# A change to a kernel

A Trainium2 kernel in Tile. Each change is traced through the code before it is run; then its result is given, and at the end why.

## The inputs

From the reference program:

~~~python
kernel_name = 'mk_perceiver_d1_seqx_r4_b6d09a'
~~~

The reference program's inputs, by name, type and shape:

~~~text
x: float32 [1, 128, 512]
ctx_2048: float32 [1, 12544, 512]
L0_xattn_Wq: float32 [512, 2048]
L0_xattn_Wk: float32 [512, 2048]
L0_xattn_Wv: float32 [512, 2048]
L0_xattn_Wo: float32 [2048, 512]
L0_attn_log_decay: float32 [16]
L0_attn_Wq: float32 [512, 512]
L0_attn_Wk: float32 [512, 512]
L0_attn_Wv: float32 [512, 512]
L0_attn_Wo: float32 [512, 512]
L0_attn_Wg1: float32 [512, 32]
L0_attn_Wg2: float32 [32, 512]
L0_attn_norm_w: float32 [512]
L0_ffn_w1: float32 [2048, 512]
L0_ffn_b1: float32 [2048]
L0_ffn_ln_g: float32 [2048]
L0_ffn_ln_b: float32 [2048]
L0_ffn_w2: float32 [512, 2048]
L0_ffn_b2: float32 [512]
~~~

## The kernel

This version passes the check below.

~~~python
from contextlib import ExitStack
import concourse.bass as bass
import concourse.tile as tile
from concourse import bass_isa, mybir
from concourse.masks import make_identity
from concourse._compat import with_exitstack
F32 = mybir.dt.float32
F32R = mybir.dt.float32r
BF16 = mybir.dt.bfloat16
I32 = mybir.dt.int32
AF = mybir.ActivationFunctionType
ALU = mybir.AluOpType
AX = mybir.AxisListType
P = 128
D = 512
NC = D // P
H = 16
HD = 128
LHD = D // H
G = 4
NG = H // G
S = 12544
NP = S // (2 * P)
FF = 2048
NF = FF // P
EPS = 1e-5
MAGIC = 12582912.0
@with_exitstack
def tile_perceiver_layer(
    ctx: ExitStack,
    tc: tile.TileContext,
    x: bass.AP,
    c: bass.AP,
    cT: bass.AP,
    x_wq: bass.AP,
    x_wkT: bass.AP,
    x_wv: bass.AP,
    x_wo: bass.AP,
    log_decay: bass.AP,
    a_wq: bass.AP,
    a_wk: bass.AP,
    a_wv: bass.AP,
    a_wo: bass.AP,
    a_wg1: bass.AP,
    a_wg2: bass.AP,
    a_norm_w: bass.AP,
    w1T: bass.AP,
    b1: bass.AP,
    ln_g: bass.AP,
    ln_b: bass.AP,
    w2T: bass.AP,
    b2: bass.AP,
    out: bass.AP,
):
    nc = tc.nc
    PSUM = bass.MemoryType.PSUM
    const = ctx.enter_context(tc.tile_pool(name="const", bufs=1))
    small = ctx.enter_context(tc.tile_pool(name="small", bufs=8))
    dram = ctx.enter_context(tc.tile_pool(name="dram", bufs=1, space=bass.MemoryType.DRAM))
    x0 = const.tile([P, D], F32, name="x0")
    nc.sync.dma_start(out=x0, in_=x)
    ident = const.tile([P, P], F32, name="ident")
    make_identity(nc, ident)
    def col(name):
        return small.tile([P, 1], F32, tag="col_" + name, name=name)
    def row_rsqrt(src, mult=1.0):
        t = small.tile(list(src.shape), F32, tag="rsq", name="rsq")
        nc.vector.tensor_scalar(t, src, mult, EPS, ALU.mult, ALU.add)
        nc.scalar.activation(t, t, AF.Sqrt)
        r = small.tile(list(src.shape), F32, tag="rsr", name="rsr")
        nc.vector.reciprocal(r, t)
        return r
    def layernorm(dst, src, width):
        n = width // 512
        st = small.tile([P, n, 6], F32, tag="bn", name="bn")
        for i in range(n):
            nc.vector.bn_stats(out=st[:, i, :], in_=src[:, i * 512 : (i + 1) * 512])
        mv = small.tile([P, 2], F32, tag="mv", name="mv")
        nc.vector.bn_aggr(out=mv, in_=st)
        r = row_rsqrt(mv[:, 1:2])
        nc.vector.tensor_scalar(dst, src, mv[:, 0:1], r, ALU.subtract, ALU.mult)
    sc_d = [[dram.tile([P, 2, 1024], F32, name=f"sc{i}_{f}") for f in range(2)] for i in range(NP)]
    mb = [const.tile([P, 1024], F32, name=f"mb{f}") for f in range(2)]
    p1 = ExitStack()
    kqp = p1.enter_context(tc.tile_pool(name="kq", bufs=1))
    kqh = kqp.tile([P, NC, 4, 512], F32R, name="kqh")
    kql = kqp.tile([P, NC, 4, 512], F32R, name="kql")
    ctp = p1.enter_context(tc.tile_pool(name="ct", bufs=2))
    with tc.tile_pool(name="pro", bufs=2) as pro, tc.tile_pool(name="pro1", bufs=1) as pro1, tc.tile_pool(
        name="ps_pro", bufs=2, space=PSUM
    ) as ps_pro:
        wq_g, wk_g = [], []
        for g in range(NG):
            t = pro.tile([P, NC, 512], F32, tag="wq", name="wq")
            nc.sync.dma_start(out=t, in_=x_wq[:, g * 512 : (g + 1) * 512].rearrange("(c p) e -> p c e", p=P))
            wq_g.append(t)
            t = pro.tile([P, G, D], F32, tag="wk", name="wk")
            nc.sync.dma_start(out=t, in_=x_wkT[g * 512 : (g + 1) * 512, :].rearrange("(h p) d -> p h d", p=P))
            wk_g.append(t)
        xn = pro1.tile([P, D], F32, name="xn")
        layernorm(xn, x0, D)
        xnT = pro1.tile([P, NC, P], F32, name="xnT")
        pt = ps_pro.tile([P, NC, P], F32, tag="t", name="pt")
        for i in range(NC):
            nc.tensor.transpose(pt[:, i, :], xn[:, i * P : (i + 1) * P], ident)
        nc.vector.tensor_copy(xnT, pt)
        def project_q(g):
            pq = ps_pro.tile([P, G, P], F32, tag="q", name="pq")
            for j in range(G):
                for cc in range(NC):
                    nc.tensor.matmul(
                        pq[:, j, :],
                        lhsT=wq_g[g][:, cc, j * HD : (j + 1) * HD],
                        rhs=xnT[:, cc, :],
                        start=(cc == 0),
                        stop=(cc == NC - 1),
                    )
            qT = pro.tile([P, G, P], F32, tag="qT", name="qT")
            nc.scalar.mul(qT, pq, HD**-0.5)
            return qT
        def project_k(g, qT):
            for cc in range(NC):
                pk = ps_pro.tile([P, G, P], F32, tag="k", name="pk")
                for j in range(G):
                    nc.tensor.matmul(
                        pk[:, j, :],
                        lhsT=wk_g[g][:, j, cc * P : (cc + 1) * P],
                        rhs=qT[:, j, :],
                        start=True,
                        stop=True,
                    )
                hi = kqh[:, cc, g, :]
                nc.scalar.copy(hi, pk.rearrange("p a b -> p (a b)"))
                nc.vector.tensor_tensor(kql[:, cc, g, :], pk.rearrange("p a b -> p (a b)"), hi, ALU.subtract)
        qT = project_q(0)
        for g in range(NG):
            nxt = project_q(g + 1) if g + 1 < NG else None
            project_k(g, qT)
            qT = nxt
    sop = p1.enter_context(tc.tile_pool(name="so", bufs=3))
    mxp = p1.enter_context(tc.tile_pool(name="mx", bufs=1))
    mx = [mxp.tile([P, 1024], F32, name=f"mx{f}") for f in range(2)]
    def load_ct(i):
        raw = ctp.tile([P, 2, NC, P], F32, tag="ctr", name="ctr")
        nc.sync.dma_start(out=raw, in_=cT[i])
        hi = ctp.tile([P, 2, NC, P], F32R, tag="cth", name="cth")
        lo = ctp.tile([P, 2, NC, P], F32R, tag="ctl", name="ctl")
        nc.scalar.copy(hi, raw)
        nc.vector.tensor_tensor(lo, raw, hi, ALU.subtract)
        return hi, lo
    with tc.tile_pool(name="ps_s", bufs=4, space=PSUM) as ps_s:
        def scores(i, f, hi, lo):
            so = sop.tile([P, 2, 1024], F32, tag="so", name="so")
            for j in range(2):
                ps = ps_s.tile([P, 2, 512], F32, tag="s", name="ps")
                for b in range(2):
                    g = 2 * f + b
                    n = 0
                    for cc in range(NC):
                        for lt, rt in ((lo, kqh), (hi, kql), (hi, kqh)):
                            nc.tensor.matmul(
                                ps[:, b, :], lhsT=lt[:, j, cc, :], rhs=rt[:, cc, g, :], start=(n == 0), stop=(n == 11)
                            )
                            n += 1
                nc.scalar.copy(so[:, j, :], ps.rearrange("p a b -> p (a b)"))
            if i == 0:
                nc.vector.tensor_tensor(mx[f], so[:, 0, :], so[:, 1, :], ALU.max)
            else:
                for j in range(2):
                    nc.vector.tensor_tensor(mx[f], mx[f], so[:, j, :], ALU.max)
            nc.sync.dma_start(out=sc_d[i][f], in_=so)
        cur = load_ct(0)
        for i in range(NP):
            nxt = load_ct(i + 1) if i + 1 < NP else None
            for f in range(2):
                scores(i, f, *cur)
                if i == NP - 1:
                    nc.gpsimd.partition_all_reduce(mb[f], mx[f], P, bass_isa.ReduceOp.max)
            cur = nxt
    p1.close()
    keep = ExitStack()
    keepp = keep.enter_context(tc.tile_pool(name="keep", bufs=1, side="right"))
    uT = [keepp.tile([P, NC, 1024], F32, name=f"uT{f}") for f in range(2)]
    lsum = [keepp.tile([P, 1024], F32, name=f"lsum{f}") for f in range(2)]
    rl = [keepp.tile([P, 1024], F32, name=f"rl{f}") for f in range(2)]
    with tc.tile_pool(name="sin", bufs=3) as sinp, tc.tile_pool(name="pr", bufs=2) as prp, tc.tile_pool(
        name="cn", bufs=2
    ) as cnp, tc.tile_pool(name="ps_u", bufs=1, space=PSUM) as ps_u:
        def load_pair(i, f):
            si = sinp.tile([P, 2, 1024], F32, tag="si", name="si")
            nc.sync.dma_start(out=si, in_=sc_d[i][f])
            raw = cnp.tile([P, 2, D], F32, tag="cr", name="cr")
            nc.sync.dma_start(out=raw, in_=c[i])
            hi = cnp.tile([P, 2, D], F32R, tag="ch", name="ch")
            lo = cnp.tile([P, 2, D], F32R, tag="cl", name="cl")
            nc.scalar.copy(hi, raw)
            nc.vector.tensor_tensor(lo, raw, hi, ALU.subtract)
            return si, hi, lo
        def soften(si, j, f):
            s = si[:, j, :]
            nc.vector.tensor_tensor(s, s, mb[f], ALU.subtract)
            pr = prp.tile([P, 1024], F32, tag="p", name="pr")
            nc.scalar.activation(pr, s, AF.Exp)
            ph = prp.tile([P, 1024], F32R, tag="ph", name="ph")
            nc.scalar.copy(ph, pr)
            return pr, ph
        def split(pr, ph, f, first):
            pl = prp.tile([P, 1024], F32R, tag="pl", name="pl")
            nc.vector.tensor_tensor(pl, pr, ph, ALU.subtract)
            if first:
                nc.vector.tensor_copy(lsum[f], pr)
            else:
                nc.vector.tensor_tensor(lsum[f], lsum[f], pr, ALU.add)
            return pl
        def weigh(pu, j, ch, cl, ph, pl, first, last):
            for b in range(2):
                for cc in range(NC):
                    n = 0
                    cs = slice(cc * P, (cc + 1) * P)
                    bs = slice(b * 512, (b + 1) * 512)
                    for lt, rt in ((cl, ph), (ch, pl), (ch, ph)):
                        nc.tensor.matmul(
                            pu[b][cc],
                            lhsT=lt[:, j, cs],
                            rhs=rt[:, bs],
                            start=(first and n == 0),
                            stop=(last and n == 2),
                        )
                        n += 1
        steps = [(f, i, j) for f in range(2) for i in range(NP) for j in range(2)]
        pairs, soft, pus = {}, {}, {}
        def start(k):
            f, i, j = steps[k]
            if j == 0:
                for n in (0, 1):
                    if k + 2 * n < len(steps):
                        f2, i2, _ = steps[k + 2 * n]
                        if (f2, i2) not in pairs:
                            pairs[f2, i2] = load_pair(i2, f2)
            soft[k] = soften(pairs[f, i][0], j, f)
        start(0)
        for k, (f, i, j) in enumerate(steps):
            if k + 1 < len(steps):
                start(k + 1)
            first, last = i == 0 and j == 0, i == NP - 1 and j == 1
            pr, ph = soft.pop(k)
            pl = split(pr, ph, f, first)
            if first:
                pus[f] = [[ps_u.tile([P, 512], F32, name=f"pu{b}_{cc}") for cc in range(NC)] for b in range(2)]
            weigh(pus[f], j, pairs[f, i][1], pairs[f, i][2], ph, pl, first, last)
            if last:
                for b in range(2):
                    for cc in range(NC):
                        dst = uT[f][:, cc, b * 512 : (b + 1) * 512]
                        if cc % 2 == 0:
                            nc.vector.tensor_copy(dst, pus[f][b][cc])
                        else:
                            nc.scalar.copy(dst, pus[f][b][cc])
                nc.gpsimd.partition_all_reduce(rl[f], lsum[f], P, bass_isa.ReduceOp.add)
                nc.vector.reciprocal(rl[f], rl[f])
    wpool = ctx.enter_context(tc.tile_pool(name="w", bufs=4))
    x1 = const.tile([P, D], F32, name="x1")
    ps_s = ctx.enter_context(tc.tile_pool(name="ps_o", bufs=1, space=PSUM))
    ps_t = ctx.enter_context(tc.tile_pool(name="ps_t", bufs=2, space=PSUM))
    ps_v = ctx.enter_context(tc.tile_pool(name="ps_v", bufs=2, space=PSUM))
    ps_m = ctx.enter_context(tc.tile_pool(name="ps_m", bufs=2, space=PSUM))
    def by_cols(w, g):
        t = wpool.tile([P, NC, 512], F32, tag="w", name="w")
        nc.sync.dma_start(out=t, in_=w[:, g * 512 : (g + 1) * 512].rearrange("(c p) e -> p c e", p=P))
        return t
    def by_rows(w, g):
        t = wpool.tile([P, 4, D], F32, tag="w", name="w")
        nc.sync.dma_start(out=t, in_=w[g * 512 : (g + 1) * 512, :].rearrange("(h p) d -> p h d", p=P))
        return t
    def transpose_into(dst, src, n):
        for i0 in range(0, n, 4):
            k = min(4, n - i0)
            pt = ps_t.tile([P, 4, P], F32, tag="t", name="pt")
            for i in range(k):
                nc.tensor.transpose(pt[:, i, :], src[:, (i0 + i) * P : (i0 + i + 1) * P], ident)
            if (i0 // 4) % 2 == 0:
                nc.vector.tensor_copy(dst[:, i0 : i0 + k, :], pt[:, :k, :])
            else:
                nc.scalar.copy(dst[:, i0 : i0 + k, :], pt[:, :k, :])
    po = ps_s.tile([P, 2, 512], F32, tag="s", name="po")
    with tc.tile_pool(name="heads", bufs=2) as heads:
        cTs = {}
        def values(g):
            f, b = g // 2, g % 2
            wv = by_cols(x_wv, g)
            pc = ps_m.tile([P, G, P], F32, tag="m", name="pc")
            for j in range(G):
                for cc in range(NC):
                    nc.tensor.matmul(
                        pc[:, j, :],
                        lhsT=wv[:, cc, j * HD : (j + 1) * HD],
                        rhs=uT[f][:, cc, b * 512 + j * P : b * 512 + (j + 1) * P],
                        start=(cc == 0),
                        stop=(cc == NC - 1),
                    )
            cTs[g] = heads.tile([P, G, P], F32, tag="cT", name="cTg")
            nc.vector.tensor_tensor(
                cTs[g].rearrange("p a b -> p (a b)"), pc.rearrange("p a b -> p (a b)"),
                rl[f][:, b * 512 : (b + 1) * 512], ALU.mult,
            )
        def outs(g):
            wo = by_rows(x_wo, g)
            for j in range(G):
                h = g * G + j
                nc.tensor.matmul(po[:, 0, :], lhsT=cTs[g][:, j, :], rhs=wo[:, j, :], start=(h == 0), stop=(h == H - 1))
        for g in range(NG + 1):
            if g < NG:
                values(g)
            if g > 0:
                outs(g - 1)
    nc.vector.tensor_tensor(x1, po[:, 0, :], x0, ALU.add)
    keep.close()
    post = ctx.enter_context(tc.tile_pool(name="post", bufs=1))
    a_w = [by_rows(w, 0) for w in (a_wq, a_wk, a_wv, a_wo)]
    wg1 = post.tile([P, NC, P], F32, name="wg1")
    nc.gpsimd.memset(wg1, 0.0)
    nc.sync.dma_start(out=wg1[:, :, :LHD], in_=a_wg1.rearrange("(c p) k -> p c k", p=P))
    wg2 = post.tile([P, D], F32, name="wg2")
    nc.gpsimd.memset(wg2, 0.0)
    nc.sync.dma_start(out=wg2[:LHD, :], in_=a_wg2)
    ld = post.tile([P, H], F32, name="ld")
    nc.sync.dma_start(out=ld, in_=log_decay.partition_broadcast(P))
    w1 = [post.tile([P, FF], F32, name=f"w1_{i}") for i in range(NC)]
    for i in range(NC):
        nc.sync.dma_start(out=w1[i], in_=w1T[i * P : (i + 1) * P, :])
    w2 = [post.tile([P, 4, D], F32, name=f"w2_{i}") for i in range(4)]
    for i in range(4):
        nc.sync.dma_start(out=w2[i], in_=w2T[i * 512 : (i + 1) * 512, :].rearrange("(f p) d -> p f d", p=P))
    rows = {}
    rpool = ctx.enter_context(tc.tile_pool(name="rows", bufs=1))
    for name, ap, n in (("nw", a_norm_w, D), ("b2", b2, D), ("b1", b1, FF), ("lg", ln_g, FF), ("lb", ln_b, FF)):
        rows[name] = rpool.tile([P, n], F32, name="row_" + name)
        nc.sync.dma_start(out=rows[name], in_=ap.partition_broadcast(P))
    di = post.tile([P, P], I32, name="di")
    nc.gpsimd.iota(di, pattern=[[1, P]], base=0, channel_multiplier=-1)
    df = post.tile([P, P], F32, name="df")
    nc.vector.tensor_copy(df, di)
    nc.vector.tensor_scalar_max(df, df, 0.0)
    decay = post.tile([P, H, P], F32, tag="decay_h", name="decay")
    for h in range(H):
        nc.scalar.activation(decay[:, h, :], df, AF.Exp, scale=ld[:, h : h + 1])
    nc.gpsimd.affine_select(
        out=decay, in_=decay, pattern=[[0, H], [1, P]], compare_op=ALU.is_ge, fill=0.0, base=0, channel_multiplier=-1
    )
    work = ctx.enter_context(tc.tile_pool(name="work", bufs=1, side="right"))
    ones = post.tile([P, P], F32, name="ones")
    nc.gpsimd.memset(ones, 1.0)
    def weight_quant(tiles, engine, name):
        parts = post.tile([P, 2, 2], F32, name=name + "_parts")
        for i, t in enumerate(tiles):
            nc.vector.tensor_reduce(
                parts[:, i // 2, i % 2 : i % 2 + 1], t, AX.XY if len(t.shape) == 3 else AX.X, ALU.add,
                apply_absolute_value=True,
            )
        part = post.tile([P, 2], F32, name=name + "_part")
        nc.vector.tensor_reduce(part, parts, AX.X, ALU.add)
        pt = ps_v.tile([P, 2], F32, tag="v", name="pt")
        nc.tensor.matmul(pt, lhsT=ones, rhs=part, start=True, stop=True)
        m = post.tile([P, 1], F32, name=name + "_m")
        nc.vector.tensor_reduce(m, pt, AX.X, ALU.add)
        nc.vector.tensor_scalar(m, m, 1.0 / (FF * D), EPS, ALU.mult, ALU.max)
        s = post.tile([P, 1], F32, name=name + "_s")
        nc.vector.reciprocal(s, m)
        for t in tiles:
            engine.tensor_scalar(t, t, s, MAGIC, ALU.mult, ALU.add)
            engine.tensor_scalar(t, t, MAGIC + 1.0, MAGIC - 1.0, ALU.min, ALU.max)
            engine.tensor_scalar(t, t, -MAGIC, 1.0, ALU.add, ALU.mult)
        return m
    m1 = weight_quant(w1, nc.vector, "wq1")
    m2 = weight_quant(w2, nc.gpsimd, "wq2")
    wq, wk, wv, wo = a_w
    xa = work.tile([P, D], F32, tag="xa", name="xa")
    layernorm(xa, x1, D)
    xaT = work.tile([P, NC, P], F32, tag="xaT", name="xaT")
    transpose_into(xaT, xa, NC)
    def project_T(w):
        pp = ps_m.tile([P, NC, P], F32, tag="m", name="pp")
        for e in range(NC):
            for cc in range(NC):
                nc.tensor.matmul(
                    pp[:, e, :],
                    lhsT=w[:, cc, e * P : (e + 1) * P],
                    rhs=xaT[:, cc, :],
                    start=(cc == 0),
                    stop=(cc == NC - 1),
                )
        return pp
    def project(lhsT, w, n):
        pp = ps_v.tile([P, D], F32, tag="v", name="pp")
        for i in range(n):
            nc.tensor.matmul(pp, lhsT=lhsT[:, i, :], rhs=w[:, i, :], start=(i == 0), stop=(i == n - 1))
        return pp
    qd = post.tile([P, NC, 4, P], F32, name="qd")
    nc.gpsimd.memset(qd, 0.0)
    pq = project_T(wq)
    for r in range(4):
        rr = slice(r * LHD, (r + 1) * LHD)
        nc.scalar.activation(qd[rr, :, r, :], pq[rr, :, :], AF.Silu)
    kT = work.tile([P, NC, P], F32, tag="kT", name="kT")
    nc.scalar.activation(kT, project_T(wk), AF.Silu)
    v = work.tile([P, D], F32, tag="v", name="v")
    nc.scalar.activation(v, project(xaT, wv, NC), AF.Silu)
    pg = ps_m.tile([P, P], F32, tag="m", name="pg")
    for cc in range(NC):
        nc.tensor.matmul(pg, lhsT=wg1[:, cc, :], rhs=xaT[:, cc, :], start=(cc == 0), stop=(cc == NC - 1))
    g1T = work.tile([P, P], F32, tag="g1T", name="g1T")
    nc.vector.tensor_copy(g1T, pg)
    pgate = ps_v.tile([P, D], F32, tag="v", name="pgate")
    nc.tensor.matmul(pgate, lhsT=g1T, rhs=wg2, start=True, stop=True)
    gate = work.tile([P, D], F32, tag="gate", name="gate")
    nc.scalar.activation(gate, pgate, AF.Sigmoid)
    po2 = ps_s.tile([P, 2, 512], F32, tag="s", name="po2")
    for e in range(NC):
        psc = ps_m.tile([P, 4, P], F32, tag="m", name="psc")
        nc.tensor.matmul(psc, lhsT=kT[:, e, :], rhs=qd[:, e, :, :], start=True, stop=True)
        sc = work.tile([P, 4, P], F32, tag="sc", name="sc", bufs=2)
        nc.vector.tensor_tensor(sc, psc, decay[:, 4 * e : 4 * e + 4, :], ALU.mult)
        for r in range(4):
            cs = slice((4 * e + r) * LHD, (4 * e + r + 1) * LHD)
            nc.tensor.matmul(po2[:, 0, cs], lhsT=sc[:, r, :], rhs=v[:, cs], start=True, stop=True)
    og = work.tile([P, D], F32, tag="og", name="og")
    nc.vector.tensor_tensor(og, po2[:, 0, :], gate, ALU.mult)
    sq = work.tile([P, D], F32, tag="sq", name="sq")
    nc.vector.tensor_tensor(sq, og, og, ALU.mult)
    ss = small.tile([P, H], F32, tag="ss", name="ss")
    nc.vector.tensor_reduce(ss, sq.rearrange("p (h e) -> p h e", h=H), AX.X, ALU.add)
    rg = row_rsqrt(ss, 1.0 / LHD)
    ogh = og.rearrange("p (h e) -> p h e", h=H)
    nc.vector.tensor_tensor(ogh, ogh, rg.unsqueeze(2).broadcast_to([P, H, LHD]), ALU.mult)
    nc.vector.tensor_tensor(og, og, rows["nw"], ALU.mult)
    ogT = work.tile([P, NC, P], F32, tag="ogT", name="ogT")
    transpose_into(ogT, og, NC)
    x2 = post.tile([P, D], F32, name="x2")
    nc.vector.tensor_tensor(x2, project(ogT, wo, NC), x1, ALU.add)
    def rms_quant(y, width, m, name):
        sq = work.tile([P, width], F32, tag="hT", name="qsq")
        sm = col("sm")
        nc.scalar.activation(sq, y, AF.Square, accum_out=sm)
        r = row_rsqrt(sm, 1.0 / width)
        nc.vector.tensor_scalar_mul(y, y, r)
        am = col("am")
        nc.vector.tensor_reduce(am, y, AX.X, ALU.max, apply_absolute_value=True)
        nc.vector.tensor_scalar_max(am, am, EPS)
        s = col("s")
        nc.vector.reciprocal(s, am)
        nc.vector.tensor_scalar_mul(s, s, 127.0)
        nc.vector.tensor_scalar(y, y, s, MAGIC, ALU.mult, ALU.add)
        nc.vector.tensor_scalar(y, y, MAGIC + 127.0, MAGIC - 128.0, ALU.min, ALU.max)
        nc.vector.tensor_scalar_add(y, y, -MAGIC)
        dq = col("dq")
        nc.vector.tensor_scalar(dq, am, m, 1.0 / 127.0, ALU.mult, ALU.mult)
        return dq
    xf = work.tile([P, D], F32, tag="xa", name="xf")
    layernorm(xf, x2, D)
    dq1 = rms_quant(xf, D, m1, "q1")
    xfT = work.tile([P, NC, P], F32, tag="xaT", name="xfT")
    transpose_into(xfT, xf, NC)
    hb = post.tile([P, FF], F32, tag="decay_h", name="hb")
    for f in range(4):
        fs = slice(f * 512, (f + 1) * 512)
        ph = ps_m.tile([P, 512], F32, tag="m", name="ph")
        for cc in range(NC):
            nc.tensor.matmul(ph, lhsT=xfT[:, cc, :], rhs=w1[cc][:, fs], start=(cc == 0), stop=(cc == NC - 1))
        nc.vector.scalar_tensor_tensor(hb[:, fs], ph, dq1, rows["b1"][:, fs], ALU.mult, ALU.add)
        nc.scalar.activation(hb[:, fs], hb[:, fs], AF.Silu)
        nc.scalar.activation(hb[:, fs], hb[:, fs], AF.Gelu)
    layernorm(hb, hb, FF)
    nc.vector.tensor_tensor(hb, hb, rows["lg"], ALU.mult)
    nc.vector.tensor_tensor(hb, hb, rows["lb"], ALU.add)
    dq2 = rms_quant(hb, FF, m2, "q2")
    hT = work.tile([P, NF, P], F32, tag="hT", name="hT")
    transpose_into(hT, hb, NF)
    py = ps_v.tile([P, D], F32, tag="v", name="py")
    for f in range(NF):
        nc.tensor.matmul(py, lhsT=hT[:, f, :], rhs=w2[f // 4][:, f % 4, :], start=(f == 0), stop=(f == NF - 1))
    y = work.tile([P, D], F32, tag="y", name="y")
    nc.vector.scalar_tensor_tensor(y, py, dq2, rows["b2"], ALU.mult, ALU.add)
    nc.vector.tensor_tensor(y, y, x2, ALU.add)
    nc.sync.dma_start(out=out, in_=y)
def kernel(
    x, ctx_2048, L0_xattn_Wq, L0_xattn_Wk, L0_xattn_Wv, L0_xattn_Wo, L0_attn_log_decay, L0_attn_Wq, L0_attn_Wk,
    L0_attn_Wv, L0_attn_Wo, L0_attn_Wg1, L0_attn_Wg2, L0_attn_norm_w, L0_ffn_w1, L0_ffn_b1, L0_ffn_ln_g,
    L0_ffn_ln_b, L0_ffn_w2, L0_ffn_b2,
):
    import numpy as np
    import concourse.bacc as bacc
    from concourse.bass_utils import run_bass_kernel_spmd
    context = np.asarray(ctx_2048)[0].reshape(NP, P, 2, NC, P)
    given = {
        "x": np.asarray(x)[0],
        "c": context.reshape(NP, P, 2, D),
        "cT": context.transpose(0, 4, 2, 3, 1),
        "x_wq": L0_xattn_Wq,
        "x_wkT": np.asarray(L0_xattn_Wk).T,
        "x_wv": L0_xattn_Wv,
        "x_wo": L0_xattn_Wo,
        "log_decay": L0_attn_log_decay,
        "a_wq": L0_attn_Wq,
        "a_wk": L0_attn_Wk,
        "a_wv": L0_attn_Wv,
        "a_wo": L0_attn_Wo,
        "a_wg1": L0_attn_Wg1,
        "a_wg2": L0_attn_Wg2,
        "a_norm_w": L0_attn_norm_w,
        "w1T": np.asarray(L0_ffn_w1).T,
        "b1": L0_ffn_b1,
        "ln_g": L0_ffn_ln_g,
        "ln_b": L0_ffn_ln_b,
        "w2T": np.asarray(L0_ffn_w2).T,
        "b2": L0_ffn_b2,
    }
    nc = bacc.Bacc("TRN2", target_bir_lowering=False, num_devices=1)
    arrays, args = {}, []
    for name, a in given.items():
        a = np.ascontiguousarray(a)
        arrays[f"in_{name}_dram"] = a
        args.append(nc.dram_tensor(f"in_{name}_dram", a.shape, mybir.dt.from_np(a.dtype), kind="ExternalInput").ap())
    args.append(nc.dram_tensor("out_0_dram", (P, D), F32, kind="ExternalOutput").ap())
    with tile.TileContext(nc) as tc:
        tile_perceiver_layer(tc, *args)
    r = run_bass_kernel_spmd(nc, [arrays], core_ids=[0])
    return r.results[0]["out_0_dram"].reshape(1, P, D)
~~~

## The check

Each version is built for the chip and then run in the instruction-level simulator with its race detector on. The run must end, and the outputs must be finite and agree with the reference within bounds. A version can fail by a data race, a semaphore race, a deadlock, NaN or inf, wrong values, a read of memory that it has not written, or a refusal by the build. The simulator fills memory that was never written with NaN and refuses most reads of bytes that still belong to an earlier tile. Tile gives a tile its slot at its first write; tiles of one tag take their slots in the order in which the code first writes them, while other ready work may be reordered; a deadlock over slots is found when the kernel is built.

## Change 1, to the kernel above

~~~diff
--- before.py
+++ after.py
@@ -59,6 +59,7 @@
     dram = ctx.enter_context(tc.tile_pool(name="dram", bufs=1, space=bass.MemoryType.DRAM))
     x0 = const.tile([P, D], F32, name="x0")
     nc.sync.dma_start(out=x0, in_=x)
+    x1 = const.tile([P, D], F32, name="x1")
     ident = const.tile([P, P], F32, name="ident")
     make_identity(nc, ident)
     def col(name):
@@ -80,186 +81,255 @@
         r = row_rsqrt(mv[:, 1:2])
         nc.vector.tensor_scalar(dst, src, mv[:, 0:1], r, ALU.subtract, ALU.mult)
     sc_d = [[dram.tile([P, 2, 1024], F32, name=f"sc{i}_{f}") for f in range(2)] for i in range(NP)]
-    mb = [const.tile([P, 1024], F32, name=f"mb{f}") for f in range(2)]
-    p1 = ExitStack()
-    kqp = p1.enter_context(tc.tile_pool(name="kq", bufs=1))
-    kqh = kqp.tile([P, NC, 4, 512], F32R, name="kqh")
-    kql = kqp.tile([P, NC, 4, 512], F32R, name="kql")
-    ctp = p1.enter_context(tc.tile_pool(name="ct", bufs=2))
-    with tc.tile_pool(name="pro", bufs=2) as pro, tc.tile_pool(name="pro1", bufs=1) as pro1, tc.tile_pool(
+    S1, S2, S3, S4, A11, A12, A22, A21 = range(8)
+    B11, B21, B22, T1, T2, T3, T4 = range(7)
+    ctp = ctx.enter_context(tc.tile_pool(name="ct", bufs=2))
+    kqx = ExitStack()
+    kqp = kqx.enter_context(tc.tile_pool(name="kq", bufs=1, side="right"))
+    kqh = [[kqp.tile([P, 2, 512], F32R, name=f"kqh{f}_{s}") for s in range(7)] for f in range(2)]
+    kql = [[kqp.tile([P, 2, 512], F32R, name=f"kql{f}_{s}") for s in range(7)] for f in range(2)]
+    def load_ct(i):
+        raw = ctp.tile([P, 8, 2, P], F32, tag="raw", name="ctr", bufs=1)
+        nc.sync.dma_start(out=raw[:, A11:, :, :], in_=cT[i])
+        return raw
+    def split_ct(raw):
+        r = lambda s: raw[:, s, :, :]
+        nc.vector.tensor_tensor(r(S1), r(A21), r(A22), ALU.add)
+        nc.vector.tensor_tensor(r(S3), r(A11), r(A21), ALU.subtract)
+        nc.vector.tensor_tensor(r(S2), r(S1), r(A11), ALU.subtract)
+        nc.vector.tensor_tensor(r(S4), r(A12), r(S2), ALU.subtract)
+        hi = ctp.tile([P, 7, 2, P], F32R, tag="hi", name="cth")
+        lo = ctp.tile([P, 7, 2, P], F32R, tag="lo", name="ctl")
+        nc.scalar.copy(hi, raw[:, :7, :, :])
+        nc.vector.tensor_tensor(lo, raw[:, :7, :, :], hi, ALU.subtract)
+        return hi, lo
+    with tc.tile_pool(name="pro", bufs=3) as pro, tc.tile_pool(name="pro1", bufs=1) as pro1, tc.tile_pool(
         name="ps_pro", bufs=2, space=PSUM
     ) as ps_pro:
-        wq_g, wk_g = [], []
-        for g in range(NG):
-            t = pro.tile([P, NC, 512], F32, tag="wq", name="wq")
-            nc.sync.dma_start(out=t, in_=x_wq[:, g * 512 : (g + 1) * 512].rearrange("(c p) e -> p c e", p=P))
-            wq_g.append(t)
-            t = pro.tile([P, G, D], F32, tag="wk", name="wk")
-            nc.sync.dma_start(out=t, in_=x_wkT[g * 512 : (g + 1) * 512, :].rearrange("(h p) d -> p h d", p=P))
-            wk_g.append(t)
-        xn = pro1.tile([P, D], F32, name="xn")
+        def load_w(h2):
+            hs = slice(h2 * 256, (h2 + 1) * 256)
+            wq = pro.tile([P, NC, 256], F32, tag="wq", name="wq")
+            nc.sync.dma_start(out=wq, in_=x_wq[:, hs].rearrange("(c p) e -> p c e", p=P))
+            wk = pro.tile([P, 2, D], F32, tag="wk", name="wk")
+            nc.sync.dma_start(out=wk, in_=x_wkT[hs, :].rearrange("(h p) d -> p h d", p=P))
+            return wq, wk
+        ws = [load_w(h2) for h2 in range(3)]
+        raw0 = load_ct(0)
+        xn = pro.tile([P, D], F32, tag="qT", name="xn", bufs=2)
         layernorm(xn, x0, D)
         xnT = pro1.tile([P, NC, P], F32, name="xnT")
-        pt = ps_pro.tile([P, NC, P], F32, tag="t", name="pt")
+        pt = ps_pro.tile([P, NC, P], F32, tag="q", name="pt")
         for i in range(NC):
             nc.tensor.transpose(pt[:, i, :], xn[:, i * P : (i + 1) * P], ident)
         nc.vector.tensor_copy(xnT, pt)
-        def project_q(g):
-            pq = ps_pro.tile([P, G, P], F32, tag="q", name="pq")
-            for j in range(G):
+        def project_q(wq):
+            pq = ps_pro.tile([P, 2, P], F32, tag="q", name="pq")
+            for j in range(2):
                 for cc in range(NC):
                     nc.tensor.matmul(
                         pq[:, j, :],
-                        lhsT=wq_g[g][:, cc, j * HD : (j + 1) * HD],
+                        lhsT=wq[:, cc, j * HD : (j + 1) * HD],
                         rhs=xnT[:, cc, :],
                         start=(cc == 0),
                         stop=(cc == NC - 1),
                     )
-            qT = pro.tile([P, G, P], F32, tag="qT", name="qT")
+            qT = pro.tile([P, 2, P], F32, tag="qT", name="qT", bufs=2)
             nc.scalar.mul(qT, pq, HD**-0.5)
             return qT
-        def project_k(g, qT):
+        def project_k(h2, wk, qT, rawb):
+            pk = ps_pro.tile([P, 2, 2, 256], F32, tag="k", name="pk")
             for cc in range(NC):
-                pk = ps_pro.tile([P, G, P], F32, tag="k", name="pk")
-                for j in range(G):
+                for j in range(2):
                     nc.tensor.matmul(
-                        pk[:, j, :],
-                        lhsT=wk_g[g][:, j, cc * P : (cc + 1) * P],
+                        pk[:, cc // 2, cc % 2, j * P : (j + 1) * P],
+                        lhsT=wk[:, j, cc * P : (cc + 1) * P],
                         rhs=qT[:, j, :],
                         start=True,
                         stop=True,
                     )
-                hi = kqh[:, cc, g, :]
-                nc.scalar.copy(hi, pk.rearrange("p a b -> p (a b)"))
-                nc.vector.tensor_tensor(kql[:, cc, g, :], pk.rearrange("p a b -> p (a b)"), hi, ALU.subtract)
-        qT = project_q(0)
-        for g in range(NG):
-            nxt = project_q(g + 1) if g + 1 < NG else None
-            project_k(g, qT)
+            g, o = h2 // 2 % 2, h2 % 2 * 256
+            nc.scalar.copy(rawb[:, :, g, :, o : o + 256], pk)
+        def operands(f, rawb):
+            b11, b12, b21, b22 = (rawb[:, a, b, :, :] for a in range(2) for b in range(2))
+            def put(s, v):
+                hi, lo = kqh[f][s], kql[f][s]
+                nc.scalar.copy(hi, v)
+                nc.vector.tensor_tensor(lo, v, hi, ALU.subtract)
+            put(B11, b11)
+            t1 = pro1.tile([P, 2, 512], F32, tag="t1", name="t1")
+            nc.vector.tensor_tensor(t1, b12, b11, ALU.subtract)
+            t2 = pro1.tile([P, 2, 512], F32, tag="t2", name="t2")
+            nc.vector.tensor_tensor(t2, b22, t1, ALU.subtract)
+            put(T2, t2)
+            nc.vector.tensor_tensor(t2, b21, t2, ALU.subtract)
+            put(T1, t1)
+            nc.vector.tensor_tensor(t1, b22, b12, ALU.subtract)
+            put(T3, t1)
+            put(B21, b21)
+            put(T4, t2)
+            put(B22, b22)
+        qT = project_q(ws[0][0])
+        for h2 in range(8):
+            if h2 + 3 < 8:
+                ws.append(load_w(h2 + 3))
+            nxt = project_q(ws[h2 + 1][0]) if h2 + 1 < 8 else None
+            if h2 % 4 == 0:
+                rawb = pro1.tile([P, 2, 2, 2, 512], F32, tag="rawb", name="rawb")
+            project_k(h2, ws[h2][1], qT, rawb)
             qT = nxt
-    sop = p1.enter_context(tc.tile_pool(name="so", bufs=3))
+            if h2 % 4 == 3:
+                operands(h2 // 4, rawb)
+            if h2 == 3:
+                cur = split_ct(raw0)
+    mbp = ctx.enter_context(tc.tile_pool(name="mb", bufs=1))
+    mb = [mbp.tile([P, 1024], F32, name=f"mb{f}") for f in range(2)]
+    iop = ctx.enter_context(tc.tile_pool(name="io", bufs=3))
+    p1 = ExitStack()
     mxp = p1.enter_context(tc.tile_pool(name="mx", bufs=1))
     mx = [mxp.tile([P, 1024], F32, name=f"mx{f}") for f in range(2)]
-    def load_ct(i):
-        raw = ctp.tile([P, 2, NC, P], F32, tag="ctr", name="ctr")
-        nc.sync.dma_start(out=raw, in_=cT[i])
-        hi = ctp.tile([P, 2, NC, P], F32R, tag="cth", name="cth")
-        lo = ctp.tile([P, 2, NC, P], F32R, tag="ctl", name="ctl")
-        nc.scalar.copy(hi, raw)
-        nc.vector.tensor_tensor(lo, raw, hi, ALU.subtract)
-        return hi, lo
-    with tc.tile_pool(name="ps_s", bufs=4, space=PSUM) as ps_s:
-        def scores(i, f, hi, lo):
-            so = sop.tile([P, 2, 1024], F32, tag="so", name="so")
-            for j in range(2):
-                ps = ps_s.tile([P, 2, 512], F32, tag="s", name="ps")
-                for b in range(2):
-                    g = 2 * f + b
-                    n = 0
-                    for cc in range(NC):
-                        for lt, rt in ((lo, kqh), (hi, kql), (hi, kqh)):
-                            nc.tensor.matmul(
-                                ps[:, b, :], lhsT=lt[:, j, cc, :], rhs=rt[:, cc, g, :], start=(n == 0), stop=(n == 11)
-                            )
-                            n += 1
-                nc.scalar.copy(so[:, j, :], ps.rearrange("p a b -> p (a b)"))
+    tmp = p1.enter_context(tc.tile_pool(name="tmp", bufs=1))
+    psx = ExitStack()
+    ps_s = psx.enter_context(tc.tile_pool(name="ps_s", bufs=8, space=PSUM))
+    def scores(i, f, hi, lo):
+        def product(ps, a, b, first):
+            n = 0
+            for cc in range(2):
+                for lt, rt in ((lo, kqh), (hi, kql), (hi, kqh)):
+                    nc.tensor.matmul(
+                        ps, lhsT=lt[:, a, cc, :], rhs=rt[f][b][:, cc, :], start=(first and n == 0), stop=(n == 5),
+                        skip_group_check=True,
+                    )
+                    n += 1
+            return ps
+        def bank():
+            return ps_s.tile([P, 512], F32, tag="s", name="ps")
+        so = iop.tile([P, 2, 1024], F32, tag="io", name="so")
+        c11, c12, c21, c22 = (so[:, j, b * 512 : (b + 1) * 512] for j in range(2) for b in range(2))
+        p1s = tmp.tile([P, 512], F32, tag="p1", name="p1s")
+        u2 = tmp.tile([P, 512], F32, tag="u2", name="u2")
+        u3 = tmp.tile([P, 512], F32, tag="u3", name="u3")
+        p1 = product(bank(), A11, B11, True)
+        nc.scalar.copy(p1s, p1)
+        p6 = product(bank(), S2, T2, True)
+        nc.vector.tensor_tensor(u2, p6, p1s, ALU.add)
+        p7 = product(bank(), S3, T3, True)
+        nc.vector.tensor_tensor(u3, p7, u2, ALU.add)
+        p5 = product(bank(), S1, T1, True)
+        nc.vector.tensor_tensor(c22, p5, u3, ALU.add)
+        p4 = product(bank(), A22, T4, True)
+        nc.vector.tensor_tensor(c21, p4, u3, ALU.add)
+        product(p1, A12, B21, False)
+        nc.scalar.copy(c11, p1)
+        product(p5, S4, B22, False)
+        def finish():
+            nc.vector.tensor_tensor(c12, p5, u2, ALU.add)
             if i == 0:
                 nc.vector.tensor_tensor(mx[f], so[:, 0, :], so[:, 1, :], ALU.max)
             else:
                 for j in range(2):
                     nc.vector.tensor_tensor(mx[f], mx[f], so[:, j, :], ALU.max)
             nc.sync.dma_start(out=sc_d[i][f], in_=so)
-        cur = load_ct(0)
-        for i in range(NP):
-            nxt = load_ct(i + 1) if i + 1 < NP else None
-            for f in range(2):
-                scores(i, f, *cur)
-                if i == NP - 1:
-                    nc.gpsimd.partition_all_reduce(mb[f], mx[f], P, bass_isa.ReduceOp.max)
-            cur = nxt
+        return finish
+    units = [(i, f) for i in range(NP - 2) for f in range(2)]
+    units += [(i, f) for f in range(2) for i in (NP - 2, NP - 1)]
+    cts = {0: cur}
+    last = None
+    for i, f in units:
+        if i + 1 not in cts and i + 1 < NP:
+            raw = load_ct(i + 1)
+        last = scores(i, f, *cts[i])
+        if (i, f) != units[-1]:
+            last()
+        if i + 1 not in cts and i + 1 < NP and (f == 1 or i == NP - 2):
+            cts[i + 1] = split_ct(raw)
+        if (i, f) == (NP - 1, 0):
+            nc.gpsimd.partition_all_reduce(mb[0], mx[0], P, bass_isa.ReduceOp.max)
+    kqx.close()
+    prx = ExitStack()
+    prp = prx.enter_context(tc.tile_pool(name="pr", bufs=2, side="right", reuse_waits="tile"))
+    def load_pair(i, f):
+        si = iop.tile([P, 2, 1024], F32, tag="io", name="si")
+        nc.sync.dma_start(out=si, in_=sc_d[i][f])
+        raw = ctp.tile([P, 2, D], F32, tag="raw", name="cr", bufs=1)
+        nc.sync.dma_start(out=raw, in_=c[i])
+        hi = ctp.tile([P, 2, D], F32R, tag="hi", name="ch")
+        lo = ctp.tile([P, 2, D], F32R, tag="lo", name="cl")
+        return si, hi, lo, raw
+    def split_pair(si, hi, lo, raw):
+        nc.scalar.copy(hi, raw)
+        nc.vector.tensor_tensor(lo, raw, hi, ALU.subtract)
+    def soften(si, j, f):
+        s = si[:, j, :]
+        nc.vector.tensor_tensor(s, s, mb[f], ALU.subtract)
+        nc.scalar.activation(s, s, AF.Exp)
+        ph = prp.tile([P, 1024], F32R, tag="ph", name="ph")
+        nc.scalar.copy(ph, s)
+        return s, ph
+    def split(pr, ph):
+        pl = prp.tile([P, 1024], F32R, tag="pl", name="pl")
+        nc.vector.tensor_tensor(pl, pr, ph, ALU.subtract)
+        return pl
+    def weigh(pu, j, ch, cl, ph, pl, first, last):
+        for b in range(2):
+            for cc in range(NC):
+                cs = slice(cc * P, (cc + 1) * P)
+                bs = slice(b * 512, (b + 1) * 512)
+                for n, (lt, rt) in enumerate(((cl, ph), (ch, pl), (ch, ph))):
+                    nc.tensor.matmul(
+                        pu[b][cc], lhsT=lt[:, j, cs], rhs=rt[:, bs], start=(first and n == 0), stop=(last and n == 2)
+                    )
+    steps = [(f, i, j) for f in range(2) for i in range(NP) for j in range(2)]
+    pairs, soft = {}, {}
+    def prefetch(k):
+        if k < len(steps):
+            f, i, j = steps[k]
+            if j == 0:
+                pairs[f, i] = load_pair(i, f)
+    def start(k):
+        if k < len(steps):
+            f, i, j = steps[k]
+            if j == 0:
+                split_pair(*pairs[f, i])
+            soft[k] = soften(pairs[f, i][0], j, f)
+    prefetch(0)
+    start(0)
+    last()
+    psx.close()
+    nc.gpsimd.partition_all_reduce(mb[1], mx[1], P, bass_isa.ReduceOp.max)
     p1.close()
     keep = ExitStack()
-    keepp = keep.enter_context(tc.tile_pool(name="keep", bufs=1, side="right"))
+    keepp = keep.enter_context(tc.tile_pool(name="keep", bufs=1))
     uT = [keepp.tile([P, NC, 1024], F32, name=f"uT{f}") for f in range(2)]
     lsum = [keepp.tile([P, 1024], F32, name=f"lsum{f}") for f in range(2)]
     rl = [keepp.tile([P, 1024], F32, name=f"rl{f}") for f in range(2)]
-    with tc.tile_pool(name="sin", bufs=3) as sinp, tc.tile_pool(name="pr", bufs=2) as prp, tc.tile_pool(
-        name="cn", bufs=2
-    ) as cnp, tc.tile_pool(name="ps_u", bufs=1, space=PSUM) as ps_u:
-        def load_pair(i, f):
-            si = sinp.tile([P, 2, 1024], F32, tag="si", name="si")
-            nc.sync.dma_start(out=si, in_=sc_d[i][f])
-            raw = cnp.tile([P, 2, D], F32, tag="cr", name="cr")
-            nc.sync.dma_start(out=raw, in_=c[i])
-            hi = cnp.tile([P, 2, D], F32R, tag="ch", name="ch")
-            lo = cnp.tile([P, 2, D], F32R, tag="cl", name="cl")
-            nc.scalar.copy(hi, raw)
-            nc.vector.tensor_tensor(lo, raw, hi, ALU.subtract)
-            return si, hi, lo
-        def soften(si, j, f):
-            s = si[:, j, :]
-            nc.vector.tensor_tensor(s, s, mb[f], ALU.subtract)
-            pr = prp.tile([P, 1024], F32, tag="p", name="pr")
-            nc.scalar.activation(pr, s, AF.Exp)
-            ph = prp.tile([P, 1024], F32R, tag="ph", name="ph")
-            nc.scalar.copy(ph, pr)
-            return pr, ph
-        def split(pr, ph, f, first):
-            pl = prp.tile([P, 1024], F32R, tag="pl", name="pl")
-            nc.vector.tensor_tensor(pl, pr, ph, ALU.subtract)
+    with tc.tile_pool(name="ps_u", bufs=1, space=PSUM, reuse_waits="tile") as ps_u:
+        prefetch(2)
+        for k, (f, i, j) in enumerate(steps):
+            first, last = i == 0 and j == 0, i == NP - 1 and j == 1
+            pr, ph = soft.pop(k)
+            pl = split(pr, ph)
+            start(k + 1)
+            prefetch(k + 3)
             if first:
+                pu = [[ps_u.tile([P, 512], F32, name=f"pu{b}_{cc}") for cc in range(NC)] for b in range(2)]
                 nc.vector.tensor_copy(lsum[f], pr)
             else:
                 nc.vector.tensor_tensor(lsum[f], lsum[f], pr, ALU.add)
-            return pl
-        def weigh(pu, j, ch, cl, ph, pl, first, last):
-            for b in range(2):
-                for cc in range(NC):
-                    n = 0
-                    cs = slice(cc * P, (cc + 1) * P)
-                    bs = slice(b * 512, (b + 1) * 512)
-                    for lt, rt in ((cl, ph), (ch, pl), (ch, ph)):
-                        nc.tensor.matmul(
-                            pu[b][cc],
-                            lhsT=lt[:, j, cs],
-                            rhs=rt[:, bs],
-                            start=(first and n == 0),
-                            stop=(last and n == 2),
-                        )
-                        n += 1
-        steps = [(f, i, j) for f in range(2) for i in range(NP) for j in range(2)]
-        pairs, soft, pus = {}, {}, {}
-        def start(k):
-            f, i, j = steps[k]
-            if j == 0:
-                for n in (0, 1):
-                    if k + 2 * n < len(steps):
-                        f2, i2, _ = steps[k + 2 * n]
-                        if (f2, i2) not in pairs:
-                            pairs[f2, i2] = load_pair(i2, f2)
-            soft[k] = soften(pairs[f, i][0], j, f)
-        start(0)
-        for k, (f, i, j) in enumerate(steps):
-            if k + 1 < len(steps):
-                start(k + 1)
-            first, last = i == 0 and j == 0, i == NP - 1 and j == 1
-            pr, ph = soft.pop(k)
-            pl = split(pr, ph, f, first)
-            if first:
-                pus[f] = [[ps_u.tile([P, 512], F32, name=f"pu{b}_{cc}") for cc in range(NC)] for b in range(2)]
-            weigh(pus[f], j, pairs[f, i][1], pairs[f, i][2], ph, pl, first, last)
+            weigh(pu, j, pairs[f, i][1], pairs[f, i][2], ph, pl, first, last)
             if last:
                 for b in range(2):
                     for cc in range(NC):
                         dst = uT[f][:, cc, b * 512 : (b + 1) * 512]
                         if cc % 2 == 0:
-                            nc.vector.tensor_copy(dst, pus[f][b][cc])
+                            nc.vector.tensor_copy(dst, pu[b][cc])
                         else:
-                            nc.scalar.copy(dst, pus[f][b][cc])
+                            nc.scalar.copy(dst, pu[b][cc])
                 nc.gpsimd.partition_all_reduce(rl[f], lsum[f], P, bass_isa.ReduceOp.add)
-                nc.vector.reciprocal(rl[f], rl[f])
-    wpool = ctx.enter_context(tc.tile_pool(name="w", bufs=4))
-    x1 = const.tile([P, D], F32, name="x1")
+            if i == 2 and j == 0 and f == 1:
+                nc.vector.reciprocal(rl[0], rl[0])
+    nc.vector.reciprocal(rl[1], rl[1])
+    prx.close()
+    wpool = ctx.enter_context(tc.tile_pool(name="w", bufs=4, side="right"))
     ps_s = ctx.enter_context(tc.tile_pool(name="ps_o", bufs=1, space=PSUM))
     ps_t = ctx.enter_context(tc.tile_pool(name="ps_t", bufs=2, space=PSUM))
     ps_v = ctx.enter_context(tc.tile_pool(name="ps_v", bufs=2, space=PSUM))
@@ -494,7 +564,7 @@
     given = {
         "x": np.asarray(x)[0],
         "c": context.reshape(NP, P, 2, D),
-        "cT": context.transpose(0, 4, 2, 3, 1),
+        "cT": context.transpose(0, 4, 2, 3, 1).reshape(NP, P, 4, 2, P)[:, :, [0, 1, 3, 2]],
         "x_wq": L0_xattn_Wq,
         "x_wkT": np.asarray(L0_xattn_Wk).T,
         "x_wv": L0_xattn_Wv,
~~~

### Trace

1. The hunks, in order.
- `x1` moves to the head of `const`.
- `mb` leaves `const` for its own pool `mbp`. `kqh`/`kql` become 28 tiles `[P, 2, 512]` in `kq`, side right.
- `ctp` is now entered on `ctx`: tags raw (1 slot), hi and lo (2 each).
- The prologue works in eight 256-column pieces (`pro`, `pro1`) with `rawb`, `t1`, `t2`.
- `iop` (3 slots of `[P, 2, 1024]`) is entered on `ctx`; `mx` and `tmp` are on `p1`; `ps_s` has 8 banks.
- `scores` becomes seven half-size products with a deferred `finish`.
- The second pass uses `io`, `raw`, `hi`, `lo`, and `pr` on the right. `keep` moves left and `wpool` right.
- Host side: `cT` is regrouped with `[0, 1, 3, 2]`.

2. Does the `cT` layout match the indices? The reshape gives index 2*j + half, so 0..3 = A11, A12, A21, A22. The permutation gives A11, A12, A22, A21, landing in `raw` slots 4..7, which match `A11, A12, A22, A21`. `hi` takes slots 0..6, all of which are written (S1..S4 by VectorE, the rest by DMA). A21 is not an operand of any product. Closed.

3. Is the algebra right? S1=A21+A22, S2=S1-A11, S3=A11-A21, S4=A12-S2. T1=B12-B11, T2=B22-T1, T3=B22-B12, and `put(T4, t2)` holds B21-T2. U2=P1+P6 and U3=U2+P7. C22=U3+P5, C21=U3+A22(B21-T2), C11=P1+A12·B21, C12=P5+S4·B22+U2. These are the Winograd identities with T4 negated, and the sum is used accordingly.

4. Is resuming `p1` and `p5` with `start=False` sound? Each is a whole bank, and the first product clears and then sets the bits. Reads by ScalarE or VectorE do not alter them (the Trainium skill's PSUM page), so the second product adds. No other `start=True` reaches that bank while the tile lives. Each VectorE add has one PSUM input and one SBUF input. Closed.

5. Is `rawb` filled before `operands`? For h2=0..3, g=0,0,1,1 and o=0,256,0,256, and `pk` supplies both K halves. All 16 KiB are written. Each `pk` matmul writes 128 columns at offset (cc//2)*512+(cc%2)*256+j*128, inside one bank. PSUM in the prologue: q 2 banks plus k 4 banks. Closed.

6. Slots in the prologue: `load_w(3)` at h2=0 needs the `wk` slot of piece 0, whose reader `project_k(0, ...)` is written later. That reader does not depend on the waiting DMA, so it can proceed as other ready work. No cycle.

7. The unit loop. (0,0) loads block 1; (0,1) loads it again, because `1 not in cts`. The first copy is never read and its slot is released after its DMA. This is wasteful but correct. (46,1) makes `cts[47]`; (47,0) makes `cts[48]`; the two live pairs fill the two slots until (48,1). `finish` for (48,1) is held while `prefetch(0)` takes the third `io` slot, so its `so` is safe. `last()` then stores it before step 98 territory needs `sc_d[48][1]`.

8. The second loop. At k=1, `start(2)` splits pair 1, then `prefetch(4)` reuses raw. At k=3, `prefetch(6)` takes the `io` slot of pair 0, last read by the `lsum` add at k=1. `start(4)` writes hi into pair 0's slot, last read by `weigh` at k=1. At k=98, new `pu` banks follow the `uT` copies of k=97. `rl[0]` and `rl[1]` are both inverted before `values`. Closed.

9. SBUF during the scores, in bytes per partition: const 4608, small 3584 (bn 768, mv 256, rsq 512, rsr 512, four col tags 1024, ss 512), ct 8192+4*7168=36864, kq 28*4096=114688, mb 8192, io 24576, mx 8192, tmp 6144. Sum 206848. The Trainium skill's SBUF page gives 224 KiB less 16 KiB of descriptor scratch, about 212992. This fits.

10. SBUF in the prologue: 4608+3584+36864+114688=159744. `pro` is 12288+12288+4096=28672. `pro1` is 2048+4096+4096+16384=26624. Sum 215040, about 2,200 above about 212,800. If only the `small` tags seen so far count, at 32 bytes each (4 tags*8*32=1024), the sum is 212480 and fits. This phase alone is on the edge and does not settle the question.

11. Which pools are still open in the tail? `ctp = ctx.enter_context(...)`, `mbp = ctx.enter_context(...)` and `iop = ctx.enter_context(...)` close only when the function returns. The printed closes are `kqx`, `psx`, `p1`, `prx` and `keep`. In the old code the corresponding `ct` and `so` were on `p1`, and `sin`/`cn` in a `with`; all were gone before `post`.

12. The tail in bytes.
- const 4608, small 3584, ct 36864, mb 8192, io 24576: 77824.
- w: 4*8192=32768, on the right: 110592.
- post: wg1 2048, wg2 2048, ld 64, w1 32768, w2 32768, di 512, df 512, decay/hb 8192, ones 512, quant scraps 256, qd 8192, x2 2048: 89920, giving 200512.
- rows: 2*2048+3*8192=28672, giving 229184.
- work: nine 2048 tiles, g1T 512, sc 4096, hT 8192: 31232, giving 260416.

13. Is the old tail consistent with this count? It had const 12800 (with mb), small 3584, w 32768, post 89920, rows 28672, work 31232: 198976, under about 208 KiB, as a passing version must be. The difference is exactly ct 36864 + io 24576 = 61440. Could `keep` or `pr` give the room back? Both are closed and excluded already. Could `small` be overestimated? It is 3.5 KiB against an excess of about 47,600 bytes. Could a different side help? Left and right share one partition, so the sum counts either way.

14. Weighing: the arithmetic, layouts, slot rotation and orders close. The prologue is marginal. The tail overflows by about 46 KiB regardless of schedule, because `ct`, `io` and `mb` stay reserved while `post`, `rows` and `work` are opened. The forecast is a refusal by the build for lack of SBUF space, before any simulation.

Verdict before the run: the build refuses it (chance of passing: 13 in 100).

### Result

The version was refused by the build.

~~~text
ValueError: Not enough space for pool "pro1" with 26 kb per partition, max_allocated=0 in MemoryType.SB. There was 23.84375 kb per partition left
  Pool allocated at kernel.py:106
  line 595, in kernel: tile_perceiver_layer(tc, *args)
~~~

## Trying a fix

The message is about `pro1`, which step 10 left open: `xnT` 2048, `t1` 4096, `t2` 4096 and `rawb` 16384 bytes make 26 kb, against 23.84375 kb left, so 2208 bytes are missing. The change's separate `t1` sets it off. After `put(B11, b11)` and the subtraction, `b11` is dead, so `t1` can live there, and no weight buffer is lost. The same slip stands in the tail (steps 11 and 12): `ct`, `mb` and `io`, 69632 bytes, stay on `ctx` under `post`, `rows` and `work`, and would overflow next. A repair must close them after `keep`, which lies above them on the left, and before `post` opens.

~~~diff
--- before.py
+++ after.py
@@ -84,5 +84,6 @@
     S1, S2, S3, S4, A11, A12, A22, A21 = range(8)
     B11, B21, B22, T1, T2, T3, T4 = range(7)
-    ctp = ctx.enter_context(tc.tile_pool(name="ct", bufs=2))
+    cix = ExitStack()
+    ctp = cix.enter_context(tc.tile_pool(name="ct", bufs=2))
     kqx = ExitStack()
     kqp = kqx.enter_context(tc.tile_pool(name="kq", bufs=1, side="right"))
@@ -157,5 +158,5 @@
                 nc.vector.tensor_tensor(lo, v, hi, ALU.subtract)
             put(B11, b11)
-            t1 = pro1.tile([P, 2, 512], F32, tag="t1", name="t1")
+            t1 = b11
             nc.vector.tensor_tensor(t1, b12, b11, ALU.subtract)
             t2 = pro1.tile([P, 2, 512], F32, tag="t2", name="t2")
@@ -182,7 +183,7 @@
             if h2 == 3:
                 cur = split_ct(raw0)
-    mbp = ctx.enter_context(tc.tile_pool(name="mb", bufs=1))
+    mbp = cix.enter_context(tc.tile_pool(name="mb", bufs=1))
     mb = [mbp.tile([P, 1024], F32, name=f"mb{f}") for f in range(2)]
-    iop = ctx.enter_context(tc.tile_pool(name="io", bufs=3))
+    iop = cix.enter_context(tc.tile_pool(name="io", bufs=3))
     p1 = ExitStack()
     mxp = p1.enter_context(tc.tile_pool(name="mx", bufs=1))
@@ -386,4 +387,5 @@
     nc.vector.tensor_tensor(x1, po[:, 0, :], x0, ALU.add)
     keep.close()
+    cix.close()
     post = ctx.enter_context(tc.tile_pool(name="post", bufs=1))
     a_w = [by_rows(w, 0) for w in (a_wq, a_wk, a_wv, a_wo)]
~~~

`pro1` falls to 22528 bytes against 24416 left. The tail falls from 260416 to 190784 bytes, and the scores stay at 206848. The in-place subtraction reads and writes `b11` element by element, after both reads in `put`. Pools close in stack order on each side. The remaining risk is a fault in the second pass, or a bound on values, that the refusal hid; the recount of slots shows none. Chance of passing: 85 in 100.

The patched version passed the check.

The run confirms that the patched version builds and agrees with the reference in the simulator; it was not run on a chip. The patch cures the fault. It gives up the separate `t1`, so the first subtraction waits for both reads in `put(B11, b11)`, and no part of the change. Two `wq` buffers would also free 4096 bytes. No run tested the `t1` hunk alone, so the tail overflow stands by arithmetic.

## Why change 1 failed

The rule that decides the case comes from the message: a pool needs its whole size, all tags and slots counted, in the space that the open pools leave. Before the change, `kq` took 65536 bytes against 114688 now, `ct` took 24576 against 36864, and `rawb`, `t1` and `t2` did not exist. The separate `t1` is thus not the only growth behind the refusal; it is a part whose removal is enough for `pro1` to fit. In the tail the same rule applies: a pool takes space until its stack closes, and there `p1` and the `with` block had released the older pools first.

On a chip. The build refuses this version, so no program exists and nothing reaches a chip.

The trace in hindsight. The outcome was right, but it was led by a different pool: steps 11 to 14 rest on the tail, while the build stopped at `pro1`.

Step 10 had the deciding sum, 215040 against about 208 KiB, and then dropped it. "This phase alone is on the edge and does not settle the question" is false. Its alternative of 1024 bytes for `small` would have fitted; the refusal rules it out. Step 14 repeats this with "The prologue is marginal".

Step 7 says "before step 98 territory needs `sc_d[48][1]`"; that block is used from step 194 and prefetched at k=191.

The tail figures recount correctly. That overflow is real by arithmetic, was never reached by a run, and is absent from the patched version.

To carry over. When a change enlarges a prologue pool or moves pools to a longer-lived stack, add every open pool at each pool's opening, with all tags and slots counted in full, and take the first total over the limit as the refusal even when it is over by only about 2 KiB.
